# A change to a kernel

A Trainium2 kernel in raw Bass. Each change is traced through the code before it is run; then its result is given, and at the end why.

## The inputs

From the reference program:

~~~python
kernel_name = 'mk_gnn_ffn_d2_gnn_r8_08fe4e'
~~~

The reference program's inputs, by name, type and shape:

~~~text
x: float32 [6250, 256]
src: int32 [106250]
dst: int32 [106250]
edge_attr_64: float32 [106250, 64]
edge_weight: float32 [106250]
L0_gnn_W_edge: float32 [64, 256]
L0_gnn_W_rel: float32 [256, 256]
L0_gnn_b_rel: float32 [256]
L0_gnn_W_root: float32 [256, 256]
L0_gnn_gamma: float32 [256]
L0_gnn_beta: float32 [256]
L0_gnn_W_res: float32 [256, 256]
L0_ffn_Wg: float32 [256, 8]
L0_ffn_bg: float32 [8]
L0_ffn_W1: float32 [8, 256, 512]
L0_ffn_b1: float32 [8, 512]
L0_ffn_W2: float32 [8, 512, 256]
L0_ffn_b2: float32 [8, 256]
L1_gnn_W: float32 [256, 256]
L1_gnn_b: float32 [256]
L1_gnn_W1: float32 [256, 256]
L1_gnn_b1: float32 [256]
L1_gnn_W2: float32 [256, 256]
L1_gnn_b2: float32 [256]
L1_ffn_W1: float32 [256, 1024]
L1_ffn_b1: float32 [1024]
L1_ffn_Wg: float32 [1024, 8]
L1_ffn_bg: float32 [8]
L1_ffn_Wd: float32 [8, 1024, 256]
L1_ffn_bd: float32 [8, 256]
~~~

## The kernel

This version passes the check below. Parts that the changes do not touch are left out, as marked.

~~~python
from contextlib import ExitStack
import numpy as np
import concourse.bass as bass
from concourse import mybir
FP32 = mybir.dt.float32
BF16 = mybir.dt.bfloat16
FP16 = mybir.dt.float16
I32 = mybir.dt.int32
I16 = mybir.dt.int16
ALU = mybir.AluOpType
ACT = mybir.ActivationFunctionType
AX = mybir.AxisListType
EngineType = mybir.EngineType
P = 128
D = 256
KD = D // P
NODES = 6250
TILES = -(-NODES // P)
NODES_PAD = TILES * P
SLOTS = TILES + 1
EDGES = 106250
COLS = 832
# ... lines 23 to 26 left out
PAIR = 2
WIDTH = PAIR * P
AHEAD = 8
# ... lines 30 to 33 left out
TAB_NEED, TAB_TILE, TAB_SLOT, TAB_FREE = range(4)
EPS = 1e-5
HALVES = 2
HALF = EDGES_PAD // HALVES
RANK_BLOCKS = 16
# ... lines 39 to 41 left out
SORTS = HALVES * RANK_BLOCKS
UNITS = -(-(RANK_LEN + TILES * (RUN - 1)) // (RUN * P))
# ... lines 44 to 59 left out
GROUP = 7
GROUPS = TILES // GROUP
WIDE = 512
WIDES = -(-NODES_PAD // WIDE)
EXPERTS = 8
TOP0, TOP1 = 2, 1
HID0, HID1 = 512, 1024
CHUNKS0 = -(-((NODES_PAD * TOP0 + EXPERTS * (P - 1)) // P) // 2) * 2
# ... lines 68 to 73 stand in the diff
    return static(i) and i == 0
def pairs(eng, n, body):
    body(0, 0)
    body(1, 1)
    if n >= 4:
        with eng.Fori(1, n // 2) as i:
            body(i * 2, 0)
            body(i * 2 + 1, 1)
    if n % 2:
        body(n - 1, 0)
def unrolled(eng, n, body):
    whole = n // AHEAD
# ... lines 86 to 92 left out
        self.nc, self.ctx, self.live = nc, ctx, []
    def sb(self, ctx, name, shape, dt):
        return ctx.enter_context(self.nc.sbuf_tensor(name, shape, dt))
    def ps(self, ctx, name, shape, dt=FP32):
        return ctx.enter_context(self.nc.psum_tensor(name, shape, dt))
    def sem(self, name):
        s = self.nc.alloc_semaphore(name=name)
        self.live.append(s)
        return s
# ... lines 102 to 105 left out
    def dram(self, name, shape, dt):
        return self.nc.dram_tensor(name, shape, dt, kind="Internal").ap()
# ... lines 108 to 113 left out
def tiles_view(a):
    return a.rearrange("(g a p) d -> g p a d", a=GROUP, p=P)
# ... lines 116 to 123 left out
def old(t, k):
    return not static(t) or t >= k
# ... lines 126 to 133 left out
def straight(eng, n, depth, body):
    for s in range(n + depth - 1):
        body(At(s, s % SLOT, None, n))
# ... lines 137 to 143 stand in the diff
        passed = c.sem(name + "_passed")
        loaded = [c.sem(f"{name}_loaded{u}") for u in range(2)]
        if ys is not None:
            r = c.sb(ctx, name + "_r", [P, 2, top, GROUP, D], FP32)
            z = c.sb(ctx, name + "_z", [P, 2, GROUP, D], FP32)
            at = c.sb(ctx, name + "_at", [P, 2, GROUP, top], I32)
            got = [c.sem(f"{name}_got{u}") for u in range(2)]
            stored = [c.sem(f"{name}_stored{u}") for u in range(2)]
# ... lines 152 to 158 stand in the diff
                y = c.sb(ctx, name + "_y", [P, 2, GROUP, D], FP32)
                turns = [range(a, min(a + 2, GROUP)) for a in range(0, GROUP, 2)]
                pt = [c.ps(ctx, f"{name}_pt{b}", [P, 2, KD, P]) for b in range(len(turns))]
# ... lines 162 to 176 left out
        block = ctx.enter_context(nc.Block())
        if beside is not None:
            beside(block)
        @block.sync
        def _(sp):
            def body(g, u):
# ... lines 183 to 190 stand in the diff
                    if old(g, 2):
                        pool.wait_ge(added, g - 1)
                    pool.tensor_copy(at[:, u], place[:, bass.ds(g * GROUP, GROUP)]).then_inc(staged, 1)
                    pool.wait_ge(staged, g + 1)
                    pool.sem_inc(passed, 1)
                    for t in range(GROUP):
                        for k in range(top):
                            pool.indirect_dma_start(
                                out=r[:, u, k, t], out_offset=None, in_=ys,
                                in_offset=bass.IndirectOffsetOnAxis(ap=at[:, u, t, k:k + 1], axis=0)).then_inc(got[u], 16)
                pairs(pool, GROUPS, body)
        @block.vector
        def _(dve):
            def body(g, u):
                if ys is not None:
                    dve.wait_ge(got[u], (g // 2) * per + per)
                    r0 = r[:, u, 0]
                    if prob is None:
                        nc.vector.tensor_tensor(r0, r0, r[:, u, 1], ALU.add).then_inc(partly, 1)
                    else:
                        nc.vector.tensor_tensor(r0, r0, prob[:, bass.ds(g * GROUP, GROUP)].unsqueeze(2).broadcast_to([P, GROUP, D]),
                                                ALU.mult).then_inc(partly, 1)
                    dve.wait_ge(partly, g + 1)
                    dve.wait_ge(loaded[u], (g // 2) * 16 + 16)
                    if old(g, 2):
                        dve.wait_ge(stored[u], (g // 2) * 16)
                        if norm is not None:
                            dve.wait_ge(normed, g - 1)
                    nc.vector.tensor_tensor(z[:, u], r0, x[:, u], ALU.add).then_inc(added, 1)
                    dve.wait_ge(added, g + 1)
                    rows = z
                else:
                    dve.wait_ge(loaded[u], (g // 2) * 16 + 16)
# ... lines 224 to 232 left out
                dve.sem_inc(passed, 1)
# ... lines 234 to 239 left out
                if row_scale is not None:
                    nc.vector.tensor_tensor(rs[:, u], rs[:, u], row_scale[:, bass.ds(g * GROUP, GROUP)],
                                            ALU.mult).then_inc(inverse, 1)
# ... lines 243 to 254 left out
        def _(act):
            def put(dst, g, tile, u, sem):
                act.dma_start(tiles_view(dst)[bass.ds(g, 1)].rearrange("o p a d -> p (o a) d"), tile[:, u]).then_inc(sem[u], 16)
            def body(g, u):
# ... lines 259 to 275 left out
                if old(g, 2):
                    act.wait_ge(turned_out[u], (g // 2) * 16)
                    act.sem_inc(passed, 1)
                for b, tiles in enumerate(turns):
                    act.wait_ge(turned, g * len(turns) + (b + 1))
                    act.sem_inc(passed, 1)
                    nc.scalar.activation(tt[:, u, :, tiles[0] * P:(tiles[-1] + 1) * P].rearrange("p k (a n) -> p a k n", n=P),
                                         pt[b][:, 0:len(tiles)], ACT.Copy).then_inc(copied, 1)
                act.wait_ge(copied, g * len(turns) + len(turns))
                act.sem_inc(passed, 1)
# ... lines 286 to 297 left out
            def _(pe):
                def body(g, u):
                    pe.wait_ge(normed, g + 1)
                    for b, tiles in enumerate(turns):
                        if old(g, 1):
                            pe.wait_ge(copied, g * len(turns) + (b + 1 - len(turns)))
                        for a in tiles:
                            for k in range(KD):
                                last = nc.tensor.transpose(pt[b][:, a % 2, k], y[:, u, a, k * P:(k + 1) * P], ident[:])
                        last.then_inc(turned, 1)
                pairs(pe, GROUPS, body)
@phase
def finish_graph(c, name, x_in, h_t, scale, shift, xn_t, w_res, ident, mv, x_out, beside=None):
    nc = c.nc
    with ExitStack() as ctx:
        x = c.sb(ctx, name + "_x", [P, SLOT, D], FP32)
# ... lines 314 to 318 left out
        po = [c.ps(ctx, f"{name}_po{u}", [P, KD, P]) for u in range(2)]
        loaded = [c.sem(f"{name}_loaded{u}") for u in range(SLOT)]
        stored = [c.sem(f"{name}_stored{u}") for u in range(SLOT)]
# ... lines 322 to 327 left out
        passed = c.sem(name + "_passed")
        block = ctx.enter_context(nc.Block())
# ... lines 330 to 332 left out
        def _(sp):
            def body(at):
                if now := at(0):
                    t, v, i = now
                    if old(t, SLOT):
                        sp.wait_ge(added, t - (SLOT - 1))
                    sp.dma_start(x[:, v], tile_rows(x_in, t)).then_inc(loaded[v], 16)
            pipeline(sp, TILES, 1, body)
# ... lines 341 to 412 left out
        x = c.sb(ctx, name + "_x", [P, SLOT, D], FP32)
# ... lines 414 to 423 left out
        po = [c.ps(ctx, f"{name}_po{u}", [P, 512]) for u in range(2)]
        pz = [c.ps(ctx, f"{name}_pz{u}", [P, KD, P]) for u in range(2)]
        loaded = [c.sem(f"{name}_loaded{u}") for u in range(SLOT)]
        stored = [c.sem(f"{name}_stored{u}") for u in range(SLOT)]
# ... lines 428 to 436 left out
        biased = c.sem(name + "_biased")
        added = c.sem(name + "_added")
        stats = c.sem(name + "_stats")
        passed = c.sem(name + "_passed")
        block = ctx.enter_context(nc.Block())
        @block.sync
        def _(sp):
            def body(at):
                if now := at(0):
                    t, v, i = now
                    if old(t, SLOT):
                        sp.wait_ge(biased, t - (SLOT - 1))
                    sp.dma_start(x[:, v], tile_rows(x_in, t)).then_inc(loaded[v], 16)
                if now := at(4):
                    t, v, i = now
                    sp.wait_ge(added, t + 1)
                    sp.dma_start(tile_rows(x_out, t), y[:, v]).then_inc(stored[v], 16)
# ... lines 454 to 500 left out
        def _(act):
            act.wait_ge(w_merged, 1)
            act.sem_inc(passed, 1)
            def body(at):
                if now := at(1):
                    t, v, i = now
                    act.wait_ge(second, t + 1)
                    if old(t, SLOT):
                        act.wait_ge(third, t - (SLOT - 1))
                    for m in range(KD):
                        last = nc.scalar.activation(h[:, v, m], pb[v % 2][:, m], ACT.Relu, bias=b_both[:, m:m + 1])
                    last.then_inc(relued, 1)
            straight(act, TILES, 2, body)
# ... lines 514 to 557 left out
def gate_pass(c, name, x_in, mv, eps, xn, scores, ident, wg, bg_row, w1=None, b1=None, beside=None):
# ... lines 559 to 562 left out
        x = c.sb(ctx, name + "_x", [P, SLOT, D], FP32)
# ... lines 564 to 574 left out
        loaded = [c.sem(f"{name}_loaded{u}") for u in range(SLOT)]
        stored = [c.sem(f"{name}_stored{u}") for u in range(SLOT)]
# ... lines 577 to 582 left out
        kept = c.sem(name + "_kept")
        passed = c.sem(name + "_passed")
        block = ctx.enter_context(nc.Block())
# ... lines 586 to 589 left out
            def body(at):
                if now := at(0):
                    t, v, i = now
                    if old(t, SLOT):
                        sp.wait_ge(normed, t - (SLOT - 1))
                    sp.dma_start(x[:, v], tile_rows(x_in, t)).then_inc(loaded[v], 16)
                if now := at(2):
                    t, v, i = now
                    sp.wait_ge(normed, t + 1)
                    sp.dma_start(tile_rows(xn, t), y[:, v]).then_inc(stored[v], 16)
# ... lines 600 to 681 left out
    def __init__(self, c, name, items, after=None):
        self.items, self.sem, self.after = items, c.nc.alloc_semaphore(name=name + "_fetched"), after
    def start(self, block):
        @block.sync
        def _(sp):
            if self.after is not None:
                sp.wait_ge(*self.after)
            for tile, src in self.items:
                sp.dma_start(tile, src).then_inc(self.sem, 16)
    def finish(self, block):
        @block.scalar
        def _(act):
            act.wait_ge(self.sem, 16 * len(self.items))
# ... lines 695 to 707 left out
        parts = c.sb(ctx, "ids_parts", [P, 4, COLS], I32)
        ew = c.sb(ctx, "ids_ew", [P, 3, COLS], FP32)
        loaded = c.sem("ids_loaded")
# ... lines 711 to 716 left out
        stored = c.sem("ids_stored")
        block = ctx.enter_context(nc.Block())
        @block.sync
        def _(sp):
            sp.dma_start(cols[:, 0], src_cols).then_inc(loaded_cols, 16)
            sp.dma_start(s_i[:], src_flat.rearrange("(p j) -> p j", p=P)).then_inc(loaded, 16)
            sp.dma_start(ew[:, 0], ew_cols).then_inc(loaded_ew, 16)
            sp.wait_ge(made, 1)
            sp.dma_start(ids_src.rearrange("(p j) -> p j", p=P), t_b[:]).then_inc(stored, 16)
            sp.wait_ge(shifted, 2)
            sp.dma_start(rec0.rearrange("(p j) w -> p (j w)", p=P), r0[:].rearrange("p j w -> p (j w)")).then_inc(stored, 16)
            sp.wait_ge(stored, 32)
        @block.scalar
        def _(act):
            act.dma_start(cols[:, 1], dst_cols).then_inc(loaded_cols, 16)
            act.dma_start(d_i[:], dst_flat.rearrange("(p j) -> p j", p=P)).then_inc(loaded, 16)
# ... lines 733 to 763 left out
    def __init__(self, c, ctx, name, consts, tab, lent=None):
        self.bucket, self.steps, self.ones, self.tab = consts["bucket"], consts["steps"], consts["ones"], tab
# ... lines 766 to 802 left out
        self.flat, self.at = flat, 0
# ... lines 804 to 808 left out
class Counts:
    BLOCK = RANK_COLS
    def __init__(self, c, ctx, carve, dst_flat, dst_tiles, src_tiles, pieces, deg_in, consts, tab, unsorted, src_part):
        self.c, self.dst_flat, self.consts, self.unsorted, self.src_part = c, dst_flat, consts, unsorted, src_part
        self.tiles, self.pieces, self.deg_in = (dst_tiles, src_tiles), pieces, deg_in
# ... lines 814 to 827 left out
    def beside(self, block):
        c, nc, consts = self.c, self.c.nc, self.consts
        K, B = RANK_BLOCKS, self.BLOCK
        ids, tile_ids, falls, hit, pc = self.ids, self.tile_ids, self.falls, self.hit, self.pc
        loaded = c.sem("ct_loaded")
        set_up = c.sem("ct_set_up")
        hits = c.sem("ct_hits")
        counted = c.sem("ct_counted")
# ... lines 836 to 857 left out
            nc.vector.tensor_copy(self.tile_of[:], consts["iota"][:, 0:BUCKETS].unsqueeze(2).broadcast_to([P, BUCKETS, B]))
# ... lines 859 to 904 left out
            nc.tensor.matmul(self.pt[0][0:1, 1:2], self.most[:], consts["ones"][:, 0:1], start=True, stop=True)
            pe.wait_ge(small_done, 1)
            nc.tensor.matmul(self.pt[0][:, 0:1], consts["before"][:], self.cnt[:], start=True, stop=True).then_inc(product, 1)
# ... lines 908 to 914 left out
        at = c.sb(ctx, name + "_attr", [PAIR * ATTR, P], FP32)
        rows = c.sb(ctx, name + "_rows", [P, PAIR, D], FP32)
# ... lines 917 to 928 left out
        passed = c.sem(name + "_passed")
        block = ctx.enter_context(nc.Block())
# ... lines 931 to 941 left out
        def _(sp):
            def body(n):
                sp.wait_ge(added, n * GROUPS + 1)
                sp.dma_start(rb[:].rearrange("p k w -> p (k w)"),
                             rec.rearrange("(q k) w -> q (k w)", k=PAIR)[bass.ds(n * P, P), :]).then_inc(got_rec, 16)
                sp.dma_start(at[:], attr_pairs[:, bass.ds(n * P, P)]).then_inc(got_at, 16)
            general(EngineType.SP, sp, body)
        @block.gpsimd
        def _(pool):
            def body(n):
                pool.wait_ge(got_rec, n * 16 + 16)
                pool.sem_inc(passed, 1)
                for k in range(PAIR):
                    pool.indirect_dma_start(out=rows[:, k], out_offset=None, in_=table,
                                            in_offset=bass.IndirectOffsetOnAxis(ap=rb[:, k, 0:1], axis=0)).then_inc(got_rows, 16)
            general(EngineType.Pool, pool, body)
# ... lines 958 to 996 left out
class EdgeSort:
    SLOTS = PERIOD * (RANK_BLOCKS + 1) + 1
    def __init__(self, c, ctx, name, ids, consts, pieces, part, sorted_, dest, tab, zero_fill):
        K = RANK_BLOCKS
        self.c, self.consts, self.pieces, self.part, self.sorted_, self.dest, self.zero_fill = c, consts, pieces, part, sorted_, dest, zero_fill
# ... lines 1002 to 1004 left out
        self.run = c.sb(ctx, name + "_run", [P, HALF_LEN], FP16)
        self.reached_run = c.sb(ctx, name + "_reached_run", [P, 1], FP32)
        self.place = c.sb(ctx, name + "_place", [P, 2, HALF_LEN], FP16)
        self.halves = c.sb(ctx, name + "_halves", [P, HALVES], FP16)
        self.runs_i = c.sb(ctx, name + "_runs_i", [P, 2, K], I32)
        self.runs = c.sb(ctx, name + "_runs", [P, K], FP32)
# ... lines 1011 to 1030 left out
        self.py = c.ps(ctx, name + "_py", [P, 512])
# ... lines 1032 to 1036 left out
        self.loaded = [c.sem(f"{name}_loaded{u}") for u in range(2)]
# ... lines 1038 to 1052 left out
        self.kept = c.sem(name + "_kept")
# ... lines 1054 to 1062 left out
        nc, K, consts = self.c.nc, RANK_BLOCKS, self.consts
        runs, first, end, tot, px, py = self.runs, self.first, self.end, self.tot, self.px, self.py
# ... lines 1065 to 1069 left out
        nc.vector.tensor_copy(self.high_of[:], consts["iota"][:, 0:HIGH].unsqueeze(2).broadcast_to([P, HIGH, TWICE]))
        nc.vector.tensor_copy(self.halves[:], consts["halves"][:]).then_inc(self.set_up, 1)
# ... lines 1072 to 1084 left out
        then(nc.vector.tensor_tensor_scan(end[:, 3], consts["ones"][:, 0:K], end[:, 2], tot[:, 1:2], ALU.mult, ALU.add))
# ... lines 1086 to 1089 left out
            nc.vector.tensor_scalar(self.leap[:, :, h], px[:, 0:K], consts["halves"][:, h:h + 1], None, ALU.mult)
# ... lines 1091 to 1094 left out
        nc, K, consts = self.c.nc, RANK_BLOCKS, self.consts
# ... lines 1096 to 1098 left out
        nc.tensor.matmul(self.py[:, 0:1], consts["before"][:], self.tot[:, 0:1], start=True, stop=True).then_inc(self.product, 1)
# ... lines 1100 to 1112 left out
        nc.vector.tensor_scalar(self.hit[:], self.ids_b[:, v], self.consts["bucket"][:, 0:1], None, ALU.is_equal).then_inc(self.hits, 1)
# ... lines 1114 to 1117 left out
        nc.vector.tensor_tensor_scan(self.run[:], self.consts["ones"][:, 0:1].broadcast_to([P, HALF_LEN]), self.hit[:], start[:, 0:1], ALU.mult, ALU.add).then_inc(self.scanned, 1)
# ... lines 1119 to 1181 left out
        whole = self.pick_lo[:, v].rearrange("p c n -> p (c n)")
# ... lines 1183 to 1200 left out
        self.c.nc.vector.tensor_scalar(self.reach[:], self.consts["iota"][:, 0:UNITS * P], self.first[:, k:k + 1], None,
                                       ALU.is_ge).then_inc(self.reached, 1)
# ... lines 1203 to 1212 left out
        at = self.px[:, 64:64 + UNITS * 2 * HALVES].rearrange("p (j h) -> p h j", h=2 * HALVES)
# ... lines 1214 to 1229 left out
    def tensor_slot(self, pe, n):
        k, r = divmod(n, PERIOD)
        K = RANK_BLOCKS
# ... lines 1233 to 1240 left out
    def scalar_slot(self, act, n):
        k, r = divmod(n, PERIOD)
        K = RANK_BLOCKS
# ... lines 1244 to 1277 left out
def aggregate_edges(c, name, table, rec, rec_words, blocks, steps, tab, node_ids, agg, attr_pairs=None, w_edge=None, beside=None, sort=None):
    nc = c.nc
    U = AHEAD
# ... lines 1281 to 1283 left out
        rows = c.sb(ctx, name + "_rows", [P, U, PAIR, D], FP32)
# ... lines 1285 to 1301 left out
        passed = c.sem(name + "_passed")
# ... lines 1303 to 1329 left out
            def body(g0, i, us):
                for u in us:
                    if not opening(i):
                        if u % 4 == 0:
                            free = numbers(EngineType.SP, TAB_FREE, g0 + u, min(4, us[-1] + 1 - u), 1, steps)
                        sp.wait_ge(summed, free[u % 4] & (1024 - 1))
                    sp.dma_start(rb[:, u].rearrange("p k w -> p (k w)"), rec_pairs[bass.ds((g0 + u) * P, P), :]).then_inc(got_rec[u], 16)
                    if u >= LANDING:
                        landing(u - LANDING, i)
                    elif not opening(i):
                        landing(u - LANDING + U, i - 1)
# ... lines 1341 to 1346 left out
                def body(s0, i, us):
                    for u in us:
                        if u % 4 == 0:
                            need = numbers(EngineType.Activation, TAB_NEED, s0 + u, min(4, us[-1] + 1 - u), 1, blocks)
                        after(act, summed, s0 + u, U)
                        act.dma_start(at[:, u], attr_pairs[:, bass.ds(need[u % 4] * P - P, P)]).then_inc(got_at[u], 16)
                        if (n := slot_after(u, i)) is not None:
                            sort.scalar_slot(act, n)
# ... lines 1355 to 1361 left out
        def _(pool):
            row_word = 0 if with_attr else 1
            def body(g0, i, us):
                for u in us:
                    pool.wait_ge(got_rec[u], i * 16 + 16)
                    pool.sem_inc(passed, 1)
                    for k in range(PAIR):
                        pool.indirect_dma_start(
                            out=rows[:, u, k], out_offset=None, in_=table,
                            in_offset=bass.IndirectOffsetOnAxis(ap=rb[:, u, k, row_word:row_word + 1], axis=0),
                        ).then_inc(got_rows[u], 16)
            repeated(pool, blocks, body)
# ... lines 1374 to 1496 left out
        def _(sp):
            for g in range(WIDES):
                n = slice(g * WIDE, g * WIDE + width(g))
                sp.dma_start(xn_t[:, :, n], xnt_in[:, :, n]).then_inc(got_xn[g], 16)
# ... lines 1501 to 1525 left out
        def _(act):
            for g in range(WIDES):
                act.wait_ge(multiplied, g + 1)
                for m in range(KD):
                    nc.scalar.activation(agg_t[:, m, g * WIDE:g * WIDE + width(g)], ph[g % 2][m][:, 0:width(g)], ACT.Relu,
                                         bias=b_rel[:, m:m + 1]).then_inc(relued, 1)
            act.wait_ge(small, 1)
            nc.scalar.activation(sd[:], mv[:, :, 1], ACT.Sqrt, bias=eps[:, 0:1]).then_inc(root, 1)
# ... lines 1534 to 1588 left out
class Degrees:
# ... lines 1590 to 1603 left out
    def beside(self, block):
# ... lines 1605 to 1652 left out
        def _(act):
            act.wait_ge(small, 4)
            nc.scalar.activation(self.sd[:], self.deg[:, 3], ACT.Sqrt).then_inc(root, 1)
            act.wait_ge(small, 7)
            act.dma_start(self.dinv_row.rearrange("(t p) -> t p", p=P), self.by_tile[:]).then_inc(stored, 16)
            act.wait_ge(stored, 16)
        @block.tensor
        def _(pe):
            def body(g, u):
                pe.wait_ge(weighted, g + 1)
                for j in range(UNROLL):
                    last = nc.tensor.matmul(self.pd[:, 0:3 * BUCKETS], self.node[:, u, :, j],
                                            self.weighted[:, u, j].rearrange("p f t -> p (f t)"),
                                            start=static(g) and g == 0 and j == 0, stop=False, skip_group_check=True)
                last.then_inc(multiplied, 1)
            pairs(pe, N, body)
            pe.wait_ge(small, 6)
            nc.tensor.transpose(self.pt[0:TILES, 0:P], self.dinv[:], self.ident[:]).then_inc(multiplied, 1)
@phase
def choose(c, name, scores, top, chunks, consts, place, expert, prob=None, beside=None):
    nc = c.nc
    E = EXPERTS
    with ExitStack() as ctx:
# ... lines 1676 to 1698 left out
        def _(act):
            if prob is not None:
                act.wait_ge(done, 2)
                nc.scalar.activation(probs[:, 1], probs[:, 0], ACT.Exp).then_inc(raised, 1)
# ... lines 1703 to 1761 left out
        def _(pe):
            pe.wait_ge(done, (6 if prob is not None else 1) + 3)
            m = mask[:].rearrange("p t e -> p (t e)")
# ... lines 1765 to 1790 stand in the diff
                if old(g, 2):
# ... lines 1792 to 1819 stand in the diff
        po = [c.ps(ctx, f"{name}_po{u}", [P, 512]) for u in range(2)]
        loaded = [c.sem(f"{name}_loaded{u}") for u in range(2)]
        stored = [c.sem(f"{name}_stored{u}") for u in range(2)]
        x_turned = c.sem(name + "_x_turned")
# ... lines 1824 to 1827 left out
        out_done = c.sem(name + "_out_done")
        passed = c.sem(name + "_passed")
# ... lines 1830 to 1843 left out
        def runs(n):
            return not static(n) or 0 <= n < chunks
        def number(eng, n):
            return eng.value_load(expert[0:1, bass.ds(n, 1)], min_val=0, max_val=EXPERTS - 1)
        @block.sync
# ... lines 1849 to 1855 stand in the diff
        def _(pe):
            def body(s, u):
                if runs(s):
                    pe.wait_ge(loaded[u], (s // 2) * 16 + 16)
# ... lines 1860 to 1863 left out
                    last.then_inc(x_turned, 1)
# ... lines 1865 to 1878 left out
                if runs(n):
                    e = number(pe, n)
                    if old(n, 2):
                        pe.wait_ge(out_done, n - 1)
# ... lines 1883 to 1891 left out
        def _(act):
            def body(s, u):
                n, v = s - 1, 1 - u
                if runs(n):
                    for b in range(nh):
                        act.wait_ge(up, n * nh + (b + 1))
                        if old(n, 2) and b == 0:
                            act.wait_ge(down, n - 1)
                        for m in range(b * 4, b * 4 + 4):
                            bias = w_own[:, v, KD * hid + m:KD * hid + m + 1] if own else b1[:, m:m + 1]
# ... lines 1902 to 1914 stand in the diff
                if runs(s):
                    if own:
                        e = number(dve, s)
                        if old(s, 2):
                            dve.wait_ge(active, s * nh + (nh - 2 * nh))
                            dve.sem_inc(passed, 1)
                        nc.vector.tensor_copy(w_own[:, u], w1[:, bass.ds(e, 1)].rearrange("p o n -> p (o n)")).then_inc(fetched, 1)
                    dve.wait_ge(x_turned, s + 1)
# ... lines 1923 to 1925 left out
                n, v = s - 2, u
                if runs(n):
                    e = number(dve, n)
# ... lines 1929 to 1936 stand in the diff
    nc = c.nc
    loaded = c.sem(name + "_loaded")
    with ExitStack() as ctx:
        block = ctx.enter_context(nc.Block())
        @block.sync
        def _(sp):
            for tile, src in items:
                sp.dma_start(tile, src).then_inc(loaded, 16)
            sp.wait_ge(loaded, 16 * len(items))
def const_arrays():
# ... lines 1947 to 1949 left out
    return {
# ... lines 1951 to 1955 left out
        "last_bucket": (tile == TILES)[:, None].astype(f),
        "tile_mask": ((half[:, None] == np.arange(HALVES)[None, :]) & (tile >= 1)[:, None] & (tile <= TILES)[:, None]).astype(f),
        "unit_of": (np.arange(UNITS)[None, :] * P + q[:, None]).astype(f),
# ... lines 1959 to 1964 stand in the diff
    }
def weights_view(w):
    return w.rearrange("(k p) n -> p k n", p=P)
# ... lines 1968 to 1972 left out
def program(nc, a, out):
    with ExitStack() as ctx:
        c = Core(nc, ctx)
        rows = {k: c.dram(k, [NODES_PAD, D], FP32) for k in ("xn0", "x1", "xn1", "x2", "y2", "x3", "xn3")}
        ids_src = c.dram("ids_src", [EDGES_PAD], BF16)
        rec0 = c.dram("rec0", [EDGES_PAD, REC0], I32)
        rec1 = c.dram("rec1", [REC1_ROWS, REC1], I32)
# ... lines 1980 to 1989 stand in the diff
        earlier = c.sb(ctx, "earlier", [P, P], FP32)
        node_ids = c.sb(ctx, "node_ids", [P, NODES_PAD], I16)
        iota = c.sb(ctx, "iota", [P, UNITS * P], FP32)
        dinv = c.sb(ctx, "dinv", [P, TILES], FP32)
        tab = [c.sb(ctx, f"tab{i}", [1, 4, n], I32) for i, n in enumerate((STEPS0, STEPS1))]
        unsorted = c.sb(ctx, "unsorted", [1, 1], I32)
        mv = c.sb(ctx, "mv", [P, TILES, 2], FP32)
        w_edge = c.sb(ctx, "w_edge", [PAIR * ATTR, D], FP32)
# ... lines 1998 to 2004 stand in the diff
        sizes = (("before", P), ("within", P), ("leap", P), ("last_bucket", 1), ("tile_mask", HALVES), ("unit_of", UNITS), ("steps", STEPS1))
        with ExitStack() as ctx_g:
            agg_t = c.sb(ctx_g, "agg_t", [P, KD, NODES_PAD], FP32)
# ... lines 2008 to 2011 left out
            with ExitStack() as ctx_c:
                pieces = c.sb(ctx_c, "pieces", [P, COLS, PIECES], BF16)
                src_part = c.sb(ctx_c, "src_part", [P, RANK_BLOCKS], FP32)
# ... lines 2015 to 2021 stand in the diff
                    @block.vector
                    def _(dve):
# ... lines 2024 to 2030 stand in the diff
                    src_tiles = c.sb(ctx_o, "src_tiles", [P, COLS], BF16)
                    tile_ids(c, a["src"], a["dst"], ids_src, rec0, pieces, dst_tiles, src_tiles, a["src_cols"], a["dst_cols"], a["ew_cols"])
                    counts = Counts(c, ctx_o, Carve(agg_t[:].rearrange("p k n -> p (k n)")), a["dst"], dst_tiles[:], src_tiles[:], pieces, deg_in, consts, tab[0], unsorted, src_part)
                    def while_norming(block):
                        @block.gpsimd
                        def _(pool):
                            pool.memset(zeros[:], 0.0).then_inc(zeroed, 1)
                        counts.beside(block)
                    rows_pass(c, "ln0", a["x"], norm=(eps, None, rows["xn0"], xnt, ident, None), beside=while_norming)
# ... lines 2040 to 2048 stand in the diff
                                beside=fetch.both, sort=sort)
                c.clear(first)
            scatter = UnitScatter(c, sorted_, dest, rec1)
            xn_t = c.sb(ctx_g, "xn_t", [P, KD, NODES_PAD], FP32)
            aggregate_any_order(c, "eu", rows["xn0"], rec0, unsorted, node_ids, agg_t, a["attr_pairs"], w_edge)
            first_dense(c, agg_t, xn_t, xnt, w["w_rel"], w["w_root"], v["b_rel"], v["gamma"], v["beta"], eps, scale, shift, ident,
                        beside=lambda b: scatter.part(b, "fd", 8))
            finish_graph(c, "o0", a["x"], agg_t, scale, shift, xn_t, w["w_res"], ident, mv, rows["x1"],
                         beside=lambda b: scatter.part(b, "o0", 6))
        with ExitStack() as ctx_f:
            expert = c.sb(ctx_f, "expert0", [1, CHUNKS0], I32)
            scores = c.sb(ctx_f, "scores0", [P, TILES, EXPERTS], FP32)
            gate_pass(c, "g0", rows["x1"], mv, eps, rows["xn1"], scores, ident, wg0, bg0,
                      beside=lambda b: scatter.part(b, "g0", 10))
            w1 = c.sb(ctx_f, "w1_0", [P, EXPERTS, KD * HID0 + HID0 // P], FP32)
            w2 = c.sb(ctx_f, "w2_0", [P, EXPERTS, HID0 // P, D], FP32)
            b2 = c.sb(ctx_f, "b2_0", [P, EXPERTS, D], FP32)
            w1_by_k = a["L0_ffn_W1"].rearrange("e (k p) n -> k p e n", p=P)
            fetch = Prefetch(c, "l0x", [(w1[:, :, k * HID0:(k + 1) * HID0], w1_by_k[k]) for k in range(KD)]
# ... lines 2068 to 2078 left out
                def while_dispatching(block):
                    fetch.finish(block)
                    degrees.beside(block)
# ... lines 2082 to 2085 left out
        b1 = c.sb(ctx, "b1_1", [P, HID1 // P], FP32)
        wg = c.sb(ctx, "wg1", [P, HID1 // P, EXPERTS], FP32)
        bg = c.sb(ctx, "bg1", [P, EXPERTS], FP32)
        with ExitStack() as ctx_g:
# ... lines 2090 to 2093 left out
            b2 = c.sb(ctx_g, "sb2", [P, D], FP32)
            dinv_b = c.sb(ctx_g, "dinv_b", [P, NODES_PAD], FP32)
            fetch = Prefetch(c, "l1d", [(w[k][:], weights_view(a["L1_gnn_" + k])) for k in w] + [(v[k][:], a["L1_gnn_" + k]) for k in v]
# ... lines 2097 to 2101 left out
        with ExitStack() as ctx_f:
            place = c.sb(ctx_f, "place1", [P, TILES, TOP1], I32)
            prob = c.sb(ctx_f, "prob", [P, TILES], FP32)
            expert = c.sb(ctx_f, "expert1", [1, CHUNKS1], I32)
            scores = c.sb(ctx_f, "scores1", [P, TILES, EXPERTS], FP32)
            w2 = c.sb(ctx_f, "w2_1", [P, EXPERTS, HID1 // P, D], FP32)
            b2 = c.sb(ctx_f, "b2_1", [P, EXPERTS, D], FP32)
# ... lines 2109 to 2117 stand in the diff
    nc = bacc.Bacc("TRN2", target_bir_lowering=False, num_devices=1)
    arrays = {k: np.ascontiguousarray(v) for k, v in inputs.items()}
    x, src, dst = arrays.pop("x"), arrays.pop("src"), arrays.pop("dst")
# ... lines 2121 to 2131 left out
    arrays["b1_experts"] = np.ascontiguousarray(arrays["L0_ffn_b1"].reshape(EXPERTS, HID0 // P, P).transpose(2, 0, 1))
    for name in ("L0_gnn_b_rel", "L0_gnn_gamma", "L0_gnn_beta", "L1_gnn_b", "L1_gnn_b1"):
        arrays[name] = np.ascontiguousarray(arrays[name].reshape(KD, P).T)
# ... lines 2135 to 2141 stand in the diff
~~~

## The check

Each version is built for the chip and then run in the instruction-level simulator with its race detector on. The run must end, and the outputs must be finite and agree with the reference within bounds. A version can fail by a data race, a semaphore race, a deadlock, NaN or inf, wrong values, a read of memory that it has not written, or a refusal by the build. The simulator fills memory that was never written with NaN and refuses most reads of bytes that still belong to an earlier tile.

## Change 1, to the kernel above

~~~diff
--- before.py
+++ after.py
@@ -68,6 +68,8 @@
 CHUNKS1 = -(-((NODES_PAD * TOP1 + EXPERTS * (P - 1)) // P) // 2) * 2
 REC0 = 2
 REC1 = 3
+ADDRESSED = D + 4
+WHOLE = 2 * D + 4
 def static(t):
     return isinstance(t, int)
 def opening(i):
@@ -137,7 +139,7 @@
 def tile_rows(a, t):
     return a[bass.ds(t * P, P), :]
 @phase
-def rows_pass(c, name, x_in, ys=None, place=None, top=0, prob=None, x_out=None, norm=None, beside=None):
+def rows_pass(c, name, x_in, ys=None, place=None, top=0, prob=None, x_out=None, norm=None, beside=None, in_order=False):
     nc = c.nc
     with ExitStack() as ctx:
         x = c.sb(ctx, name + "_x", [P, 2, GROUP, D], FP32)
@@ -152,7 +154,7 @@
             staged = c.sem(name + "_staged")
             partly = c.sem(name + "_partly")
             added = c.sem(name + "_added")
-            per = 16 * GROUP * top
+            per = 16 * top if in_order else 16 * GROUP * top
         if norm is not None:
             eps, row_scale, out, turned_t, ident, keep = norm
             if keep is None:
@@ -183,8 +185,11 @@
                 if old(g, 2):
                     sp.wait_ge(normed if ys is None else added, g - 1)
                 sp.dma_start(x[:, u], tiles_view(x_in)[bass.ds(g, 1)].rearrange("o p a d -> p (o a) d")).then_inc(loaded[u], 16)
+                if in_order:
+                    for k in range(top):
+                        sp.dma_start(r[:, u, k], tiles_view(ys[k])[bass.ds(g, 1)].rearrange("o p a d -> p (o a) d")).then_inc(got[u], 16)
             pairs(sp, GROUPS, body)
-        if ys is not None:
+        if ys is not None and not in_order:
             @block.gpsimd
             def _(pool):
                 def body(g, u):
@@ -1765,26 +1770,48 @@
             nc.tensor.matmul(pk[:, 0:TILES * E], consts["earlier"][:], m, start=True, stop=True)
             nc.tensor.matmul(pn[:, 0:TILES * E], consts["ones"][:], m, start=True, stop=True).then_inc(counted, 1)
 @phase
-def dispatch(c, name, xn, place, top, xs, beside=None):
+def dispatch(c, name, xn, place, top, xs, beside=None, rows_id=None, x_rows=None, prob=None):
     nc = c.nc
     with ExitStack() as ctx:
-        x = c.sb(ctx, name + "_x", [P, 2, GROUP, D], FP32)
+        width = xs.shape[1]
+        sources = top if rows_id is not None else 1
+        x = c.sb(ctx, name + "_x", [P, 2, sources, GROUP, width], FP32)
         at = c.sb(ctx, name + "_at", [P, 2, GROUP, top], I32)
         loaded = [c.sem(f"{name}_loaded{u}") for u in range(2)]
         gone = [c.sem(f"{name}_gone{u}") for u in range(2)]
         staged = c.sem(name + "_staged")
+        addressed = c.sem(name + "_addressed")
         passed = c.sem(name + "_passed")
         block = ctx.enter_context(nc.Block())
         if beside is not None:
             beside(block)
         per = 16 * GROUP * top
+        parts = [(xn, k, 0) for k in range(sources)] + ([(x_rows, 0, D)] if x_rows is not None else [])
         @block.sync
         def _(sp):
             def body(g, u):
                 if not (static(g) and g < 2):
                     sp.wait_ge(gone[u], (g // 2) * per)
-                sp.dma_start(x[:, u], tiles_view(xn)[bass.ds(g, 1)].rearrange("o p a d -> p (o a) d")).then_inc(loaded[u], 16)
+                for rows, k, at_word in parts:
+                    sp.dma_start(x[:, u, k, :, at_word:at_word + D],
+                                 tiles_view(rows)[bass.ds(g, 1)].rearrange("o p a d -> p (o a) d")).then_inc(loaded[u], 16)
             pairs(sp, GROUPS, body)
+        if rows_id is not None:
+            @block.vector
+            def _(dve):
+                def body(g, u):
+                    if not (static(g) and g < 2):
+                        dve.wait_ge(gone[u], (g // 2) * per)
+                    tiles = bass.ds(g * GROUP, GROUP)
+                    word = width - 4
+                    if prob is not None:
+                        nc.vector.tensor_copy(x[:, u, 0, :, word + 1], prob[:, tiles])
+                    for k in range(sources):
+                        last = nc.vector.tensor_copy(x[:, u, k, :, word].bitcast(I32), rows_id[:, tiles, k])
+                    last.then_inc(addressed, 1)
+                nc.vector.memset(x[:, :, :, :, width - 4:], 0.0).then_inc(addressed, 1)
+                dve.wait_ge(addressed, 1)
+                pairs(dve, GROUPS, body)
         @block.gpsimd
         def _(pool):
             def body(g, u):
@@ -1792,28 +1819,41 @@
                     pool.wait_ge(gone[u], (g // 2) * per)
                     pool.sem_inc(passed, 1)
                 pool.tensor_copy(at[:, u], place[:, bass.ds(g * GROUP, GROUP)]).then_inc(staged, 1)
-                pool.wait_ge(loaded[u], (g // 2) * 16 + 16)
+                pool.wait_ge(loaded[u], ((g // 2) * 16 + 16) * len(parts))
                 pool.sem_inc(passed, 1)
+                if rows_id is not None:
+                    pool.wait_ge(addressed, g + 2)
+                    pool.sem_inc(passed, 1)
                 pool.wait_ge(staged, g + 1)
                 pool.sem_inc(passed, 1)
                 for t in range(GROUP):
                     for k in range(top):
                         pool.indirect_dma_start(
                             out=xs, out_offset=bass.IndirectOffsetOnAxis(ap=at[:, u, t, k:k + 1], axis=0),
-                            in_=x[:, u, t], in_offset=None).then_inc(gone[u], 16)
+                            in_=x[:, u, k if sources > 1 else 0, t], in_offset=None).then_inc(gone[u], 16)
             pairs(pool, GROUPS, body)
             pool.wait_ge(gone[0], per * ((GROUPS + 1) // 2))
             pool.wait_ge(gone[1], per * (GROUPS // 2))
 @phase
-def experts(c, name, xs, ys, chunks, expert, ident, hid, w1, b1, w2, b2, beside=None):
+def experts(c, name, xs, ys, chunks, expert, ident, hid, w1, b1, w2, b2, beside=None, lane=None):
     nc = c.nc
     nh = hid // 512
     kh = hid // P
     own = b1 is None
     with ExitStack() as ctx:
-        x = c.sb(ctx, name + "_x", [P, 2, D], FP32)
+        width = xs.shape[1]
+        addressed, whole = width >= ADDRESSED, width == WHOLE
+        x = c.sb(ctx, name + "_x", [P, 2, width], FP32)
         x_t = c.sb(ctx, name + "_xt", [P, 2, KD, P], FP32)
         h_t = c.sb(ctx, name + "_ht", [P, 2, kh, P], FP32)
+        if addressed:
+            rows_at = c.sb(ctx, name + "_rows_at", [P, chunks], I32)
+            at = c.sb(ctx, name + "_at", [P, 2, 1], I32)
+            noted = c.sem(name + "_noted")
+            staged = c.sem(name + "_staged")
+        if whole:
+            kept = c.sb(ctx, name + "_kept", [P, 2, D + 4], FP32)
+            biased = c.sem(name + "_biased")
         y = c.sb(ctx, name + "_y", [P, 2, D], FP32)
         px = [c.ps(ctx, f"{name}_px{u}", [P, KD, P]) for u in range(2)]
         ph = [[c.ps(ctx, f"{name}_ph{u}{b}", [P, 4, P]) for b in range(nh)] for u in range(2)]
@@ -1849,7 +1889,9 @@
         def _(sp):
             def body(n, u):
                 if old(n, 2):
-                    sp.wait_ge(x_turned, n - 1)
+                    sp.wait_ge(noted if addressed else x_turned, n - 1)
+                    if addressed:
+                        sp.wait_ge(x_turned, n - 1)
                 sp.dma_start(x[:, u], xs[bass.ds(n * P, P), :]).then_inc(loaded[u], 16)
             pairs(sp, chunks, body)
         @block.tensor
@@ -1902,13 +1944,31 @@
                             last = nc.scalar.activation(h_t[:, v, m], ph[v][b][:, m % 4], ACT.Gelu, bias=bias)
                         last.then_inc(active, 1)
                 n, v = s - 2, u
-                if runs(n):
+                if runs(n) and not addressed:
                     act.wait_ge(out_done, n + 1)
                     act.sem_inc(passed, 1)
                     act.dma_start(ys[bass.ds(n * P, P), :], y[:, v]).then_inc(stored[v], 16)
             stages(act, body)
-            for v in range(2):
-                act.wait_ge(stored[v], 16 * (chunks // 2))
+            if not addressed:
+                for v in range(2):
+                    act.wait_ge(stored[v], 16 * (chunks // 2))
+        if addressed:
+            @block.gpsimd
+            def _(pool):
+                def body(n, u):
+                    pool.wait_ge(out_done, n + 1)
+                    pool.sem_inc(passed, 1)
+                    if old(n, 2):
+                        pool.wait_ge(stored[u], (n // 2) * 16)
+                        pool.sem_inc(passed, 1)
+                    pool.tensor_copy(at[:, u], rows_at[:, bass.ds(n, 1)]).then_inc(staged, 1)
+                    pool.wait_ge(staged, n + 1)
+                    pool.sem_inc(passed, 1)
+                    pool.indirect_dma_start(out=ys, out_offset=bass.IndirectOffsetOnAxis(ap=at[:, u, 0:1], axis=0),
+                                            in_=y[:, u], in_offset=None).then_inc(stored[u], 16)
+                pairs(pool, chunks, body)
+                for v in range(2):
+                    pool.wait_ge(stored[v], 16 * (chunks // 2))
         @block.vector
         def _(dve):
             def body(s, u):
@@ -1929,8 +1989,23 @@
                     dve.wait_ge(down, n + 1)
                     if old(n, 2):
                         dve.wait_ge(stored[v], (n // 2) * 16)
-                    nc.vector.tensor_tensor(y[:, v], po[v][:, 0:D], b2[:, bass.ds(e, 1)].rearrange("p o n -> p (o n)"),
-                                            ALU.add).then_inc(out_done, 1)
+                    with_bias = nc.vector.tensor_tensor(y[:, v], po[v][:, 0:D], b2[:, bass.ds(e, 1)].rearrange("p o n -> p (o n)"), ALU.add)
+                    if whole:
+                        with_bias.then_inc(biased, 1)
+                        dve.wait_ge(biased, n + 1)
+                        dve.wait_ge(noted, n + 1)
+                        nc.vector.scalar_tensor_tensor(y[:, v], y[:, v], kept[:, v, D + 1:D + 2], kept[:, v, 0:D],
+                                                       ALU.mult, ALU.add).then_inc(out_done, 1)
+                    else:
+                        with_bias.then_inc(out_done, 1)
+                if runs(s) and addressed:
+                    dve.wait_ge(loaded[u], (s // 2) * 16 + 16)
+                    code = x[:, u, width - 4:width - 3].bitcast(I32)
+                    if whole:
+                        if old(s, 2):
+                            dve.wait_ge(out_done, s - 1)
+                        nc.vector.tensor_copy(kept[:, u], x[:, u, D:])
+                    nc.vector.tensor_scalar(rows_at[:, bass.ds(s, 1)], code, lane[:, 0:1], None, ALU.max).then_inc(noted, 1)
             stages(dve, body)
 @phase
 def load_all(c, name, items):
@@ -1959,6 +2034,8 @@
         "steps": np.arange(STEPS1, dtype=f)[None, :],
         "node_ids": np.arange(NODES_PAD, dtype=np.int16)[None, :],
         "iota": np.arange(UNITS * P, dtype=f)[None, :],
+        "rows_code": (P + np.arange(TILES)[None, :, None] * P + q[:, None, None]).astype(np.int32),
+        "lane": q[:, None].astype(f),
         "earlier": (q[:, None] < q[None, :]).astype(f),
         "ident": np.eye(P, dtype=f),
         "halves": (half[:, None] == np.arange(HALVES)[None, :]).astype(f),
@@ -1980,10 +2057,11 @@
         xnt = c.dram("xnt", [P, KD, NODES_PAD], FP32)
         deg_in = c.dram("deg_in", [P, DEG_LEN], BF16)
         dinv_row = c.dram("dinv_row", [NODES_PAD], FP32)
-        xs = [c.dram(f"xs{i}", [n * P, D], FP32) for i, n in enumerate((CHUNKS0, CHUNKS1))]
-        ys = [c.dram(f"ys{i}", [n * P, D], FP32) for i, n in enumerate((CHUNKS0, CHUNKS1))]
+        xs = [c.dram("xs0", [CHUNKS0 * P, D], FP32), c.dram("xs1", [CHUNKS1 * P, WHOLE], FP32)]
+        ys = [c.dram("ys0", [CHUNKS0 * P, D], FP32)]
         ident = c.sb(ctx, "ident", [P, P], FP32)
         eps = c.sb(ctx, "eps", [P, 1], FP32)
+        lane = c.sb(ctx, "lane", [P, 1], FP32)
         ones = c.sb(ctx, "ones", [P, P], FP32)
         halves = c.sb(ctx, "halves", [P, HALVES], FP32)
         bucket = c.sb(ctx, "bucket", [P, 1], FP32)
@@ -1998,7 +2076,7 @@
         wg0 = c.sb(ctx, "wg0", [P, KD, EXPERTS], FP32)
         bg0 = c.sb(ctx, "bg0", [P, EXPERTS], FP32)
         place0 = c.sb(ctx, "place0", [P, TILES, TOP0], I32)
-        consts = {"ident": ident, "ones": ones, "halves": halves, "bucket": bucket, "earlier": earlier, "node_ids": node_ids, "iota": iota}
+        consts = {"ident": ident, "ones": ones, "halves": halves, "bucket": bucket, "earlier": earlier, "lane": lane, "node_ids": node_ids, "iota": iota}
         set_const = c.sem("set_const")
         sorted_ = c.sb(ctx, "sorted", [P, SORTS, HIGH, REC1], I32)
         dest = c.sb(ctx, "dest", [P, HALVES, RANK_BLOCKS, UNITS], I32)
@@ -2015,7 +2093,7 @@
                 for k, n in sizes:
                     consts[k] = c.sb(ctx_c, k, [P, n], FP32)
                 widths = {"steps": STEPS1, "node_ids": NODES_PAD, "iota": UNITS * P}
-                names = ("ident", "halves", "bucket", "earlier", "node_ids", "iota") + tuple(k for k, n in sizes)
+                names = ("ident", "lane", "halves", "bucket", "earlier", "node_ids", "iota") + tuple(k for k, n in sizes)
                 load_all(c, "const", [(w_edge[k * ATTR:(k + 1) * ATTR], a["L0_gnn_W_edge"]) for k in range(PAIR)]
                          + [(consts[k][:], a[k].broadcast_to([P, widths[k]]) if k in widths else a[k]) for k in names])
                 with nc.Block() as block:
@@ -2024,7 +2102,7 @@
                         nc.vector.memset(ones[:], 1.0).then_inc(set_const, 1)
                         nc.vector.memset(eps[:], EPS).then_inc(set_const, 1)
                         dve.wait_ge(set_const, 2)
-                zeros = c.sb(ctx_c, "zeros", [P, CHUNKS0 * D // 128], FP32)
+                zeros = c.sb(ctx_c, "zeros", [P, WHOLE // 2], FP32)
                 zeroed = c.sem("fill_zeroed")
                 with ExitStack() as ctx_o:
                     dst_tiles = c.sb(ctx_o, "dst_tiles", [P, COLS], BF16)
@@ -2040,9 +2118,9 @@
                 fetch = Prefetch(c, "l0d", [(w[k][:], weights_view(a["L0_gnn_W" + k[1:]])) for k in w]
                                  + [(v[k][:], a["L0_gnn_" + k]) for k in v]
                                  + [(wg0[:], weights_view(a["L0_ffn_Wg"])), (bg0[:], row_view(a["L0_ffn_bg"], EXPERTS))])
-                zero_fill = [(x.rearrange("(p r) d -> p (r d)", p=P)[:, j * n * D // 32:(j + 1) * n * D // 32].rearrange("p (i m) -> p i m", i=4),
-                              zeros[:, 0:n * D // 128].unsqueeze(1).broadcast_to([P, 4, n * D // 128]))
-                             for x, n in zip(xs, (CHUNKS0, CHUNKS1)) for j in range(32)]
+                zero_fill = [(x.rearrange("(p r) d -> p (r d)", p=P)[:, 2 * j * x.shape[1]:2 * (j + 1) * x.shape[1]].rearrange("p (i m) -> p i m", i=4),
+                              zeros[:, 0:x.shape[1] // 2].unsqueeze(1).broadcast_to([P, 4, x.shape[1] // 2]))
+                             for x, n in zip(xs, (CHUNKS0, CHUNKS1)) for j in range(n // 2)]
                 first = len(c.live)
                 sort = EdgeSort(c, ctx_c, "so", ids_src, consts, pieces, src_part, sorted_, dest, tab[1], zero_fill)
                 aggregate_edges(c, "e0", rows["xn0"], rec0, REC0, BLOCKS0, STEPS0, tab[0], node_ids, agg_t, a["attr_pairs"], w_edge,
@@ -2109,9 +2187,12 @@
             gate_pass(c, "g1", rows["x3"], mv, eps, rows["xn3"], scores, ident, wg, bg, w1, b1)
             fetch = Prefetch(c, "l1x", [(w2[:], a["L1_ffn_Wd"].rearrange("e (k p) n -> p e k n", p=P)), (b2[:], all_rows(a["L1_ffn_bd"]))])
             choose(c, "c1", scores, TOP1, CHUNKS1, consts, place, expert, prob, beside=fetch.start)
-            dispatch(c, "d1", rows["xn3"], place, TOP1, xs[1], beside=fetch.finish)
-            experts(c, "x1", xs[1], ys[1], CHUNKS1, expert, ident, HID1, w1, b1, w2, b2)
-            rows_pass(c, "m1", rows["x3"], ys[1], place, TOP1, prob, out)
+            rows_code = c.sb(ctx_f, "rows_code", [P, TILES, TOP1], I32)
+            def while_dispatching(block):
+                fetch.finish(block)
+            load_all(c, "code", [(rows_code[:], a["rows_code"])])
+            dispatch(c, "d1", rows["xn3"], place, TOP1, xs[1], beside=while_dispatching, rows_id=rows_code, x_rows=rows["x3"], prob=prob)
+            experts(c, "x1", xs[1], out, CHUNKS1, expert, ident, HID1, w1, b1, w2, b2, lane=lane)
 def kernel(**inputs):
     import concourse.bacc as bacc
     from concourse.bass_utils import run_bass_kernel_spmd as run
@@ -2135,7 +2216,7 @@
     arrays.update(const_arrays())
     aps = {k: nc.dram_tensor("in_" + k, v.shape, mybir.dt.from_np(v.dtype), kind="ExternalInput").ap()
            for k, v in arrays.items()}
-    out = nc.dram_tensor("out", (NODES_PAD, D), FP32, kind="ExternalOutput").ap()
+    out = nc.dram_tensor("out", (P + NODES_PAD, D), FP32, kind="ExternalOutput").ap()
     program(nc, aps, out)
     result = run(nc, [{"in_" + k: v for k, v in arrays.items()}], core_ids=[0])
-    return np.asarray(result.results[0]["out"])[:NODES]
+    return np.asarray(result.results[0]["out"])[P:P + NODES]
~~~

### Trace

1. The hunks, in order.
 - Constants: `ADDRESSED` = 260, `WHOLE` = 516.
 - `rows_pass`: `in_order` flag, a changed `per`, SP loads of `r`, pool block gated.
 - `dispatch`: `x` becomes `[P,2,sources,GROUP,width]`. `addressed` semaphore, `parts` list and a DVE block are new, and the `loaded` threshold is scaled.
 - `experts`: wider `x`, new `rows_at`, `at`, `kept`, `noted`, `staged`, `biased`. The store moves from an ACT DMA to a pool indirect DMA.
 - Constants `rows_code` and `lane`; `xs1` is 516 wide; `ys1` is gone; `zeros` and `zero_fill` are recut.
 - The tail of `program` drops the `m1` rows_pass. `out` gains P rows and the result slice shifts.

2. `rows_pass`. No printed call sets `in_order`, so `per` stays `16 * GROUP * top` and the pool block still runs when `ys` is given. The printed remaining users see the old behaviour.

3. `dispatch` with `rows_id=None` (the first layer). `width` = 256, `sources` = 1, `parts` has one entry, and the threshold is `((g//2)*16+16)*1`. The DMA source `x[:, u, 0, t]` is `[P,256]`. Same traffic as before; `addressed` is allocated and idle.

4. `d1`. `width` = 516, `sources` = 1, and `parts` writes words 0:256 from xn3 and 256:512 from x3. DVE writes words 512 (code) and 513 (prob), and memset covers 512:516. All 516 words are therefore written before the pool reads `x[:, u, 0, t]`.
 - `loaded[u]`: two DMAs of 16 per visit. g=0 waits 32; g=4 waits (32+16)*2 = 96 = three visits; g=6 waits 128 on slot 0, four visits. Two DMAs share the semaphore, but the wait is for the total. The next visit's pair is issued only after `gone[u]` reaches the full count, so later increments cannot fill it early.
 - `addressed`: memset gives 1 and each body gives 1. g=0 waits 2, g=3 waits 5, g=6 waits 8 = 1+7.

5. Could DVE overwrite code words while a scatter still reads them? At g=2 it waits `gone[0] >= 112`, which is 7 DMAs of 16 from visit 0. At g=6 it waits 336, three visits. SP has the same waits. The memset comes before body 0 with `dve.wait_ge(addressed, 1)` between, so that write pair is ordered. The prob copy carries no increment, but the code copy after it does. VectorE is strict FIFO, and the Trainium skill's PSUM page attaches completion to an engine instruction's increment; the later copy's increment follows the earlier one. SP and DVE bytes are disjoint.

6. Shapes: `prob[:, tiles]` is `[P,7]` and `x[:, u, 0, :, 513]` is `[P,7]`. `rows_id[:, tiles, 0]` is `[P,7]` I32 into a same-width bitcast. The memset pattern has free dims 2,1,7,4, which fits four. Codes reach at most 128+6271 = 6399, well below 2^24, so the fp32 datapath is exact.

7. `xs1` initialisation. 58 rows of 516 words per partition; `j` runs to 29, each slice is 1032 words = 4 x 258, and 29*1032 = 58*516. For `xs0`, 53 slices of 512 = 106*256. `zeros` has 258 columns, enough for both 258 and 128. The list grows from 64 to 82 items. The lines in `EdgeSort` that consume `zero_fill` are left out, so whether all 82 are issued cannot be checked; this stays open without a printed fault.

8. `experts` for the first layer: width 256 gives `addressed` False. `sp.wait_ge(x_turned, n - 1)`, the ACT store and `out_done` remain.

9. `experts` for `x1`, slot reuse of `x`. SP for n=2 waits `noted >= 1` and `x_turned >= 1`. `noted` follows both the `kept` copy and the code read of chunk 0, and `x_turned` follows the PE read. A middle trip, n=20, waits 19 on both, which is chunk 18. Closed.

10. `kept`. It is written at s and read at s+2 in the same slot. At s=2, `scalar_tensor_tensor` for chunk 0 runs first, then `dve.wait_ge(out_done, 1)` precedes the overwrite. At s=57, `out_done >= 56` covers chunk 55, the same slot. The read waits `noted >= n+1`, so the copy before it is complete. Slice `D:` has 260 words: 0:256 the x3 row, 256 the code, 257 the prob. `kept[:, v, D + 1:D + 2]` is prob. The formula (y+b2)*prob + x3 equals what `m1` computed.

11. `y`. The bias add waits `stored[v] >= (n//2)*16`. The in-place step waits `biased >= n+1`, which satisfies the Trainium skill's warning that a VectorE read-after-write needs a semaphore. Pool waits `out_done >= n+1` before its DMA. PE reuses `po` after `out_done`, which comes later than the PSUM read.

12. `rows_at` and `at`. Pool copies column n after `out_done >= n+1`; DVE had waited `noted >= n+1` before giving that. `at[:, u]` is overwritten only after `stored[u] >= (n//2)*16`. `staged` reaches n+1 by each trip. The final wait is 16*29 per slot for 58 chunks, matching 29 DMAs.

13. A cycle? DVE body s needs `x_turned` s+1, `down` for s-2, and the load of s. SP loads s+2 after `noted` s+1. PE stage s needs load s, which needs DVE body s-2, which needs `down` for s-4 from PE stage s-2. Everything points backwards. Pool only trails `out_done`, and DVE's `stored` wait is for chunk n-2. No cycle.

14. Filler rows. A zero code gives max(0, lane) = p, so one DMA never repeats a row; real codes start at 128. The last chunk is always filler: 7288/128 gives at most 57 used chunks. So rows 0..127 of `out` are written several times. DMAs n and n+1 use different slots and no wait lies between them. Is this a DRAM race? Kept row and prob are zero, so the written value is zero each time, provided the hidden chunk expert number gives finite weights. The rows lie outside `[P:P + NODES]`, so no result depends on the order. Strictly, two adjacent filler chunks write the same bytes unordered. The passing `dispatch` issues seven scatters through the full `xs` pattern with no wait between them, so the detector does not flag overlapping declared ranges; whether it resolves rows dynamically is unknown. This is the main doubt.

15. Constants and tail. `lane` is `[P,1]`, in `consts` and in the load list. `rows_code` is `[128,49,1]` int32, loaded by `load_all` before `d1`, code = P+128t+q, matching the shifted slice. `fetch.finish` still runs inside `d1`. The `m1` removal takes only its own waits; pool's last waits hold the output DMAs.

16. Space. `d1` `x` grows by 14560 B to 28896 B beside 65536+8192 B of weights, while the first graph layer holds two 50176 B tiles. Experts grow by about 4.3 KiB. The full total cannot be formed, but this phase is not obviously the peak.

17. Weighing: no certain fault in the printed lines. The riskiest new access is the unordered scatter of filler rows to `out[0:128]`, followed by the unseen use of the 82-item `zero_fill`. The riskiest slot reuse, `kept`, is closed by `dve.wait_ge(out_done, s - 1)`. The forecast is that it passes, with a data race as the alternative.

Verdict before the run: it passes the check (chance of passing: 69 in 100).

### Result

The version failed with a data race.

~~~text
RaceCondition: Single-core race (core 0)
WRITE(out) without proper synchronization with prior op WRITE(out) that updates x1_stored1 to 144, but this WRITE only waited on x1_stored1 >= 128 since its last clear or decrement (820 increments before that are not counted). Both are SDMA packets (numbered per (queue, engine) ring, over the whole run, in the order their producers registered them): prior is packet #2186 on SWDGE queue 0 (qPoolDynamic) engine 7; current is packet #2187 on SWDGE queue 0 (qPoolDynamic) engine 7: same ring (engine 7), but no packet from #2186 up to (not including) #2187 carries DMB or WB, and a bit on the later p [cut]
Prior Instruction I-49987 :  PL DMACopy out=[dt.float32@out_set:[[256, 6400], [1, 256]]] in=[dt.float32@x1_y_set+256:[[512, 128], [1, 256]], dt.int32@x1_at_set+1:[[2, 128], [1, 1]], R[Pool_last_index_49985]] queue=qPoolDynamic mode=Copy oob_is_err=True cce_op=AluOpType.bypass single_packet=False ant_dge_precooked=False  update:S[x1_stored1]+=16
Current Instruction I-49967 :  PL DMACopy out=[dt.float32@out_set:[[256, 6400], [1, 256]]] in=[dt.float32@x1_y_set:[[512, 128], [1, 256]], dt.int32@x1_at_set:[[2, 128], [1, 1]], R[Pool_last_index_49965]] queue=qPoolDynamic mode=Copy oob_is_err=True cce_op=AluOpType.bypass single_packet=False ant_dge_precooked=False  update:S[x1_stored0]+=16
~~~

## Trying a fix

Step 14's doubt is the fault: prior `stored1` to 144 is chunk 17, current on `stored0` is chunk 18, whose pool had waited only 128 there, chunk 15. The repair can order each scatter into `out` after its predecessor; a pool wait keeps filler addressing intact. The message is cut.

~~~diff
--- before.py
+++ after.py
@@ -1965,4 +1965,7 @@
                     pool.wait_ge(staged, n + 1)
                     pool.sem_inc(passed, 1)
+                    if old(n, 1):
+                        pool.wait_ge(stored[1 - u], (n // 2) * 16 + 16 * u)
+                        pool.sem_inc(passed, 1)
                     pool.indirect_dma_start(out=ys, out_offset=bass.IndirectOffsetOnAxis(ap=at[:, u, 0:1], axis=0),
                                             in_=y[:, u], in_offset=None).then_inc(stored[u], 16)
~~~

Chunk 1 waits `stored[0]` at 16, chunk 17 at 144, and chunk 18 waits `stored[1]` at 144, exactly the predecessor's completion. Every scatter then follows all earlier ones, and the next increment of that semaphore is issued after the wait. The awaited DMA is already issued, so no cycle arises, and no space is added. What remains is a later fault that the race hid, such as wrong values in `out`; the traced formulas make that unlikely. Chance of passing: 88 in 100.

The patched version passed the check.

The run confirms that ordering each scatter after its predecessor closes the race and that no later fault was hidden behind it. It was not run on a chip. The patch cures the fault, keeps the lane addressing, and gives up the overlap of neighbouring stores, including pairs with no filler row in common. The kept `if old(n, 2):` wait is now redundant, since trip n-1 has already waited for chunk n-2.

## Why change 1 failed

The deciding rule comes from the Trainium skill's DMA page: a later packet on one ring is not ordered after an earlier packet's write, and nothing is ordered across engines. For two such writes, one order that a kernel can make is a wait on the earlier DMA's completion semaphore before the later DMA is issued. Before the change, `ys[bass.ds(n * P, P), :]` gave every chunk its own rows, so a wait for chunk n-2 was enough.

On a chip the writes are equally unordered, yet the returned result is unharmed: rows 0 to 127 are never read back and `[P:P + NODES]` cuts them off. That follows from the code and is not run.

The trace in hindsight. Step 14 found the very place: "two adjacent filler chunks write the same bytes unordered". It then discounted it because "The passing `dispatch` issues seven scatters through the full `xs` pattern with no wait between them". That comparison shows only that overlapping declared ranges are tolerated. `dispatch` scatters to assigned places, likely distinct ones, though the lines that compute them are left out; `ALU.max` with `lane[:, 0:1]` gives row p in every chunk whose lane p is filler, so two chunks that share a filler lane write one row. The message names no row. That chunks 17 and 18 share a filler lane is inferred from this code and from the distinct codes of real rows, since the lines that compute the places are left out. Equal zero values and a discarded region were allowed to soften the verdict, though a data race was on the failure list whatever the values.

The wait arithmetic was already available: at chunk n, `pool.wait_ge(stored[u], (n // 2) * 16)` covers chunk n-2 and not n-1. Step 17 should have made this overlap the forecast.

The trace also miscounts the chunks. `CHUNKS1` rounds 7288 // 128 = 56 up to an even number, so it is 56 and not 58. Steps 7, 10, 12, 14 and 17 should read 28 slices for `xs1` (28*1032 = 56*516), 53 + 28 = 81 zero-fill items, a last chunk of 55 (at s=55, `out_done >= 54` covers chunk 53) and 28 stores per slot. Step 14 is therefore also wrong that the last chunk is always filler: at most 56 chunks are used, and there are 56. Dump rows still repeat: if each of the 6272 padded nodes takes one place, 56 * 128 - 6272 = 896 lanes are filler, and they share 128 rows. The slot and wait arguments hold with these counts.

To carry over. When a scatter sends padding rows to a shared dump area, compute the rows for two neighbouring DMAs and find the wait between them. If the rows repeat and double-buffer waits reach only two trips back, the checker reports a race even when the values are equal and discarded.
